# A change to a kernel

A Trainium2 kernel in raw Bass. Each change is traced through the code before it is run; then its result is given, and at the end why.

## The inputs

From the reference program:

~~~python
kernel_name = 'mk_lm_tower_d2_tok_ids256_r4_27cbf0'
~~~

The reference program's inputs, by name, type and shape:

~~~text
x: int32 [64, 256]
L0_tok_emb_2: float32 [125000, 64]
L0_tok_emb_3: float32 [125000, 64]
L0_tok_emb_4: float32 [125000, 64]
L0_attn_gamma: float32 [64]
L0_attn_beta: float32 [64]
L0_attn_Wq: float32 [64, 256]
L0_attn_Wk: float32 [64, 256]
L0_attn_Wv: float32 [64, 256]
L0_attn_Wg: float32 [64, 256]
L0_attn_bg: float32 [256]
L0_attn_Wo: float32 [256, 64]
L0_attn_bo: float32 [64]
L0_ffn_ln1_w: float32 [64]
L0_ffn_ln2_w: float32 [64]
L0_ffn_wq: float32 [64, 64]
L0_ffn_wk: float32 [32, 64]
L0_ffn_wv: float32 [32, 64]
L0_ffn_wo: float32 [64, 64]
L0_ffn_router_w: float32 [8, 64]
L0_ffn_w1: float32 [8, 170, 64]
L0_ffn_w2: float32 [8, 64, 170]
L0_ffn_w3: float32 [8, 170, 64]
L1_attn_W_in: float32 [64, 256]
L1_attn_conv_k: float32 [4, 128]
L1_attn_conv_b: float32 [128]
L1_attn_W_x: float32 [128, 144]
L1_attn_W_dt: float32 [16, 128]
L1_attn_b_dt: float32 [128]
L1_attn_A_log: float32 [128, 64]
L1_attn_D_param: float32 [128]
L1_attn_W_out: float32 [128, 64]
L1_ffn_Wr: float32 [64, 64]
L1_ffn_br: float32 [64]
L1_ffn_W1: float32 [64, 64, 128]
L1_ffn_b1: float32 [64, 128]
L1_ffn_W2: float32 [64, 128, 64]
L1_ffn_b2: float32 [64, 64]
~~~

## The kernel

This version passes the check below. Parts that the changes do not touch are left out, as marked.

~~~python
import math
from contextlib import ExitStack
import concourse.bass as bass
from concourse import mybir
F32 = mybir.dt.float32
BF16 = mybir.dt.bfloat16
I32 = mybir.dt.int32
U32 = mybir.dt.uint32
ALU = mybir.AluOpType
ACT = mybir.ActivationFunctionType
AX_X = mybir.AxisListType.X
P = 128
SEQ, LEN, D = 64, 256, 64
TILES = SEQ * LEN // P
# ... lines 15 to 20 left out
class Kit:
# ... lines 22 to 27 left out
    def sb(self, ctx, name, shape, dt=F32):
        return ctx.enter_context(self.nc.sbuf_tensor(name, shape, dt))
# ... lines 30 to 40 left out
        done, self.used = self.used, []
# ... lines 42 to 62 left out
    def hold(self, eng, sem, value):
        eng.wait_ge(sem, value)
        eng.sem_inc(self.held, 1)
def bcast(ap, n):
    return ap.unsqueeze(2).to_broadcast([ap.shape[0], ap.shape[1], n])
def embed_and_logits(nc, kit, a, H, YT, LOGITS):
    G = 8
    STEPS = TILES // G
    with ExitStack() as c:
        sb = lambda n, s, d=F32: kit.sb(c, n, s, d)
# ... lines 73 to 127 left out
        def _(dve):
# ... lines 129 to 133 left out
            dve.sem_inc(gath_free, 2)
# ... lines 135 to 165 left out
            with dve.Fori(0, STEPS // 2) as i:
                for b in range(2):
# ... lines 168 to 184 left out
                    dve.tensor_reduce(st[:, 2], sq[:], AX_X, ALU.add).then_inc(ssum, 1)
# ... lines 186 to 195 left out
        def _(act):
            act.wait_ge(w_in, 48)
            act.wait_ge(cleared, 4)
            with act.Fori(0, STEPS) as i:
                kit.hold(act, ssum, i + 1)
                act.activation(st[:, 1], st[:, 2], ACT.Sqrt, bias=eps2[:], scale=(1 + LN_EPS) / D).then_inc(root, 1)
                kit.hold(act, t_done, i + 1)
                act.activation(yt[:], ps_t[:], ACT.Identity, bias=gb[:, 1:2], scale=gb[:, 0:1]).then_inc(yt_ready, 1)
                act.activation(YT[:, bass.ds(i * 4, 4), :], ps_t[:], ACT.Identity, bias=gb[:, 1:2], scale=gb[:, 0:1]).then_inc(yt_ready, 1)
                for p in range(4):
                    kit.hold(act, proj, i * 4 + p + 1)
                    act.activation(qk[:, p % 2, 0, :], ps_qk[:, p % 2, 0, :], ACT.Copy).then_inc(q_out, 1)
# ... lines 208 to 240 left out
def row_softmax(nc, kit, a, LOGITS, MIX):
    scale = 1.0 / (32 ** 0.5) / (LEN ** 0.5)
    with ExitStack() as c:
        sb = lambda n, s, d=F32: kit.sb(c, n, s, d)
# ... lines 245 to 256 left out
        def _(dve):
# ... lines 258 to 260 left out
            dve.tensor_tensor(prob[:], LOGITS[:], bcast(st[:, 0], SEQ), ALU.subtract).then_inc(lmax, 1)
# ... lines 262 to 274 left out
        def _(act):
            act.wait_ge(lmax, 1)
            act.activation(prob[:], prob[:], ACT.Exp, scale=scale).then_inc(expd, 1)
# ... lines 278 to 284 left out
def row_attention_out(nc, kit, a, H, YT, MIX, h1):
    N = TILES // 2
    with ExitStack() as c:
        sb = lambda n, s, d=F32: kit.sb(c, n, s, d)
# ... lines 289 to 305 left out
        o_done, og_out, t_done, ogt_out, h_done, h_out, stored = (sem(n) for n in ("o_done", "og_out", "t_done3", "ogt_out", "h_done", "h_out", "stored3"))
# ... lines 307 to 325 left out
        def _(act):
            def values(i, b):
                kit.hold(act, vg_done, i * 2 + b + 3)
                act.activation(v[:, b], ps_vg[:, b, 0], ACT.Copy).then_inc(v_out, 1)
            def gates(i, b):
                kit.hold(act, gz_out, i * 2 + b + 1)
                act.activation(gz[:, b], gz[:, b], ACT.Sigmoid).then_inc(sig, 1)
            def turned(i, b):
                kit.hold(act, t_done, i * 2 + b + 1)
                act.activation(ogt[:, b].rearrange("p l k t -> p (l k t)"), ps_t[:].rearrange("p l k t -> p (l k t)"), ACT.Copy).then_inc(ogt_out, 1)
# ... lines 336 to 349 left out
        def _(dve):
            dve.sem_inc(vg_done, 2)
# ... lines 352 to 360 left out
            def residual(i):
# ... lines 362 to 365 left out
                dve.tensor_tensor(hh, hh, res[:], ALU.add).then_inc(h_out, 2)
# ... lines 367 to 377 left out
        def _(pe):
# ... lines 379 to 385 left out
            def attend(i, b):
# ... lines 387 to 389 left out
                mm.then_inc(o_done, 1)
            def turn(i, b):
                kit.hold(pe, og_out, i * 2 + b + 1)
                if b == 1:
                    kit.hold(pe, ogt_out, i * 2 + 1)
                for l in range(2):
                    for k in range(2):
                        mm = pe.transpose(ps_t[:, l, k, :], og[:, b, l, 128 * k:128 * k + 128], ident[:])
                mm.then_inc(t_done, 1)
# ... lines 399 to 434 left out
def causal_attention(nc, kit, a, h1, H, X2):
    with ExitStack() as c:
        sb = lambda n, s, d=F32: kit.sb(c, n, s, d)
# ... lines 438 to 477 left out
        def need(eng, name, value):
            if not isinstance(value, int) or value > 0:
                kit.hold(eng, s[name], value)
# ... lines 481 to 507 left out
        def _(sp):
# ... lines 509 to 511 left out
            with sp.Fori(0, SEQ) as n:
                kit.hold(sp, s["rows_in"], n * 16 + 16)
                sp.dma_start(H[:, bass.ds(n * 2, 2), :], h1.rearrange("s (two p) d -> p (s two) d", p=P)[:, bass.ds(n * 2, 2), :]).then_inc(s["rows_in"], 16)
# ... lines 515 to 535 left out
        def _(dve):
            dve.memset(wo[:], 0.0).then_inc(s["zeroed"], 1)
            dve.sem_inc(s["rows_in"], 16)
            dve.sem_inc(s["o_out"], 1)
# ... lines 540 to 582 left out
        def _(act):
# ... lines 584 to 587 left out
            def step(b, r, at):
                if at(b, 3):
# ... lines 590 to 592 left out
                    act.activation(ht[:], ps_a[:, 0:LEN], ACT.Copy, scale=ln1[:]).then_inc(s["ht_out"], 1)
                def turned(g, count):
                    need(act, "t_done", b * 3 + g + 1)
                    act.activation(ET[:, g], ps_t[:, 0], ACT.Copy).then_inc(s["t_outa"], 1)
# ... lines 597 to 611 left out
        def _(pe):
# ... lines 613 to 629 left out
            def turn(r, g):
                for h in range(4):
                    mm = pe.transpose(ps_t[:, g % 2, h, :], E[:, r % 2, h, P * g:P * g + P], ident[:])
                mm.then_inc(s["t_done"], 1)
# ... lines 634 to 657 left out
            def step(b, r, at):
# ... lines 659 to 672 left out
                if at(b, -1):
# ... lines 674 to 680 left out
                    mm.then_inc(s["o_done"], 1)
# ... lines 682 to 689 left out
def dense_experts(nc, kit, a, H, X2, xs):
    NE, HID = 8, 170
# ... lines 692 to 703 left out
    with ExitStack() as c:
        sb = lambda n, s, d=F32: kit.sb(c, n, s, d)
# ... lines 706 to 738 left out
        rest = sb("rest5", [P, T, NE])
# ... lines 740 to 755 left out
        names = ("w_in ready sq_ready var_ready fl_ready flt_done flt_out router lg_out gap_ready th_ready w_ready wtt_done wtt_out "
                 "ups gated upped wide wide_out xw_ready hid_p down od_out o_done acc_ready out pad_ready padded").split()
# ... lines 758 to 794 left out
        def _(pool):
# ... lines 796 to 824 left out
            def block_of(i, two=True, three=True):
                for j in range(MIXED):
                    hidden(i, j)
                if two:
# ... lines 829 to 840 left out
            block_of(BLOCKS - 2, two=False, three=False)
            block_of(BLOCKS - 1, two=False, three=False)
        @block.vector
        def _(dve):
            dve.wait_ge(s["w_in"], 16 * LOADS)
            dve.wait_ge(s["ready"], 1)
            dve.sem_inc(s["out"], 1)
            dve.sem_inc(s["gated"], 2)
            dve.sem_inc(s["upped"], 2)
            dve.sem_inc(s["down"], PAIRS + 1)
            dve.sem_inc(s["xw_ready"], 1)
            dve.sem_inc(s["od_out"], 1)
# ... lines 853 to 859 left out
            def variance(n):
                kit.hold(dve, s["sq_ready"], n + 1)
                dve.tensor_reduce(st[:], sq[:], AX_X, ALU.add)
                dve.drain()
                dve.tensor_scalar(var[:], st[:], 1.0 / D, RMS_EPS, ALU.mult, ALU.add).then_inc(s["var_ready"], 1)
            def ranked(n):
# ... lines 866 to 871 left out
                dve.tensor_tensor(gap[:], top[:], bcast(top[:, :, 0], 8), ALU.subtract).then_inc(s["gap_ready"], 1)
# ... lines 873 to 886 left out
            def shares(n):
                dve.tensor_reduce(m[:, 0], es[:, 0], AX_X, ALU.add)
# ... lines 889 to 907 left out
            def parts(n):
                dve.tensor_copy(w3[:, :, 0], wb[:, 0])
                dve.tensor_tensor(rest[:], wt[:], wb[:, 0], ALU.subtract)
                dve.drain()
                dve.tensor_copy(wb[:, 1], rest[:])
                dve.drain()
                dve.tensor_copy(w3[:, :, 1], wb[:, 1])
                dve.tensor_tensor(w3[:, :, 2], rest[:], wb[:, 1], ALU.subtract).then_inc(s["w_ready"], 1)
# ... lines 916 to 924 left out
            def output(i):
                rows = H[:, bass.ds(i * T, T), :]
                kit.hold(dve, s["acc_ready"], i + 1)
                kit.hold(dve, s["o_done"], i + 1)
                dve.tensor_tensor(rows, acc[:], ps_r[:, 0:T * D].rearrange("p (t d) -> p t d", t=T), ALU.add).then_inc(s["out"], 1)
            def block_of(i, b, before=True, after=True, two=True):
                for j in range(CH):
# ... lines 932 to 936 left out
                    if two and j == 1:
# ... lines 938 to 949 left out
            block_of(BLOCKS - 2, 0, two=False)
            block_of(BLOCKS - 1, 1, after=False, two=False)
            output(BLOCKS - 1)
        @block.scalar
        def _(act):
# ... lines 955 to 957 left out
            def flat_at(n, b):
                kit.hold(act, s["flt_done"], n + 1)
                act.activation(flt[:, b], ps_r[:], ACT.Copy, scale=ln2[:]).then_inc(s["flt_out"], 1)
            def curve(n):
                kit.hold(act, s["gap_ready"], n + 1)
                act.activation(th[:], gap[:], ACT.Tanh, scale=0.5).then_inc(s["th_ready"], 1)
            def turned(n, b):
                kit.hold(act, s["wtt_done"], n + 1)
                act.activation(wtt[:, b], ps_r[0:24, :], ACT.Copy).then_inc(s["wtt_out"], 1)
            def gathered(i):
                kit.hold(act, s["down"], (i + 2) * (PAIRS + 1))
                act.activation(od[:], ps_d[:], ACT.Copy).then_inc(s["od_out"], 1)
            def block_of(i, b, before=True, after=True):
                for j in range(CH):
                    r = slice(0, size[j])
                    kit.hold(act, s["ups"], i * CH + j + 1)
                    act.activation(gate[r, j % 4], ps_g[r, (j + b) % 2], ACT.Silu).then_inc(s["gated"], 1)
                    if j in (2, 3, 5):
# ... lines 976 to 978 left out
                        act.activation(wide_s[rm, m], ps_w[rm], ACT.Copy).then_inc(s["wide_out"], 1)
# ... lines 980 to 998 left out
        def _(pe):
# ... lines 1000 to 1012 left out
            def turn_weights(n):
                kit.hold(pe, s["w_ready"], n + 1)
# ... lines 1015 to 1061 left out
            def out_rows(i):
# ... lines 1063 to 1065 left out
                mm.then_inc(s["o_done"], 1)
# ... lines 1067 to 1102 left out
def mamba(nc, kit, a, H, bc_dram):
    CHUNKS, SC = 8, 8
    PIECES = SC // 2
    TC = SC * LEN // P
    CW = SC * LEN
    NS, DI, RANK, TAPS = 64, 128, 16, 4
    GROUP = 4
    with ExitStack() as c:
        sb = lambda n, s, d=F32: kit.sb(c, n, s, d)
        sem = lambda n: kit.sem(c, n)
        ident = sb("ident6", [P, P])
        w_in = sb("w_in6w", [P, 2 * DI])
        wtap = sb("wtap6", [P, TAPS, DI])
        w_x = sb("w_x6", [DI, RANK + 2 * NS])
        w_dt = sb("w_dt6", [RANK, DI])
        wxt = sb("wxt6", [RANK, DI])
        wz = sb("wz6", [DI, DI])
        w_out = sb("w_out6", [DI, D])
        chan = sb("chan6", [DI, 7])
        chant = sb("chant6", [7, DI])
        pick = sb("pick6", [7, TAPS, P])
        A = sb("A6", [DI, NS])
        before = sb("before6", [NS, NS])
        slots = sb("slots6", [NS, NS])
        slots_i = sb("slots_i6", [NS, NS], I32)
# ... lines 1128 to 1150 stand in the diff
        flag = sb("flag6", [NS, 4])
        place = sb("place6", [NS, NS])
        dead = sb("dead6", [NS, DI])
# ... lines 1154 to 1175 stand in the diff
        def flat(ap):
            return ap.rearrange("p a l -> p (a l)")
        def two(p):
            return slice(2 * p, 2 * p + 2)
        def need(eng, name, value):
            if value > 0:
# ... lines 1182 to 1190 stand in the diff
            with eng.Fori(0, NS // GROUP ** 2) as far:
                with eng.If(far * GROUP ** 2 < count):
                    with eng.Fori(0, GROUP) as mid:
                        with eng.If((far * GROUP + mid) * GROUP < count):
                            with eng.Fori(0, GROUP) as near:
                                k = (far * GROUP + mid) * GROUP + near
                                with eng.If(k < count):
                                    body(row, k, done)
        @block.sync
        def _(sp):
            for dst, src in ((ident[:], a["ident"]), (chan[:], a["mb_chan"]), (w_in[0:D], a["mb_win"]), (w_in[D:P], a["mb_win"]),
                             (w_x[:], a["mb_wx"]), (w_dt[:], a["mb_wdt"]), (w_out[:], a["mb_wout"]), (A[:], a["mb_alog"]), (before[:], a["before"])):
                sp.dma_start(dst, src).then_inc(s["w_in"], 16)
            for ch in range(CHUNKS):
                def rows(row, k, done):
                    state = sp.value_load(row[0:1, bass.ds(k, 1)], min_val=0, max_val=NS - 1)
                    for j, dst, name in ((0, Bb, "b"), (1, Cb, "c")):
                        kit.hold(sp, s[name + "_free"], done + k + 1)
                        got = bc_dram[j, bass.ds(state, 1), ch * CW:(ch + 1) * CW]
                        sp.dma_start(flat(dst[:]), got.to_broadcast([DI, CW])).then_inc(s[name + "_in"], 16)
# ... lines 1211 to 1213 left out
                sp.sem_inc(s["todo_read"], 1)
        @block.gpsimd
        def _(pool):
            pool.memset(half[:], -0.5)
            pool.iota(slots_i[:], pattern=[[1, NS]], base=0, channel_multiplier=0)
            pool.iota(index_i[:], pattern=[[0, 1]], base=0, channel_multiplier=1).then_inc(s["consts"], 1)
            pool.drain()
            def roots(n):
                need(pool, "var_ready", n + 1)
                pool.tensor_tensor(rs[:], var[:], half[:], ALU.pow).then_inc(s["rs_ready"], 1)
# ... lines 1224 to 1272 stand in the diff
                    need(act, "yg_ready", (n - 1) * PIECES + p + 1)
                    act.activation(Gt[:, two(p)], ps_c[p][:], ACT.Silu).then_inc(s["g_out"], 1)
            def store(n, p):
                need(act, "bc_out", n * PIECES + p + 1)
                at = n * CW + p * 2 * LEN
                act.dma_start(bc_dram.rearrange("j n w -> (j n) w")[:, at:at + 2 * LEN], flat(bc[:, p % 2])).then_inc(stored[p % 2], 16)
            def mixes(n):
                need(act, "flag_ready", n - 1)
                for p in range(PIECES):
                    need(act, "bc_done", n * PIECES + p + 1)
                    use = n * (PIECES // 2) + p // 2
                    if use > 0:
                        act.wait_ge(stored[p % 2], 16 * use)
                    act.activation(last[:, n % 2, two(p)], ps_z[p % 2][:, :, LEN - 1], ACT.Copy)
                    act.activation(bc[:, p % 2], ps_z[p % 2][:], ACT.Copy).then_inc(s["bc_out"], 1)
                    if p > 0:
                        store(n, p - 1)
                store(n, PIECES - 1)
            def powers(ch):
# ... lines 1292 to 1303 stand in the diff
                need(act, "gate_done", (n - 2) * PIECES)
                for q in range(2):
                    need(act, "xt_done", n * 2 + q + 1)
                    act.activation(xt[:, n % 3, q, :, 3:LEN + 3], ps_t[:], ACT.Copy).then_inc(s["xt_out"], 1)
# ... lines 1308 to 1351 stand in the diff
            dve.wait_ge(s["turned"], 1)
            dve.tensor_copy(wxt[:], ps_f[0:RANK, P:2 * P])
            dve.tensor_copy(chant[:], ps_f[0:7, 0:P]).then_inc(s["weights_ready"], 1)
            dve.wait_ge(s["spread"], 1)
            for tap in range(TAPS):
                dve.tensor_tensor(wtap[:, tap], w_in[:, 0:DI], ps_c[tap][:, 0, 0:DI], ALU.mult)
            dve.tensor_copy(wz[:], ps_f[:, 2 * P:3 * P]).then_inc(s["weights_ready"], 1)
            dve.wait_ge(s["consts"], 3)
# ... lines 1360 to 1363 left out
            def norm(n):
                need(dve, "xt_done", n * 2)
                for q in range(2):
                    tiles = slice(8 * q, 8 * q + 8)
                    rows = H[:, n * TC + 8 * q:n * TC + 8 * q + 8, :].rearrange("p (h i) d -> p i h d", h=2)
                    dve.tensor_reduce(st[:, 0, tiles].rearrange("p (i h) -> p i h", h=2), rows, AX_X, ALU.add)
                dve.drain()
                dve.tensor_scalar(st[:, 1], st[:, 0], 1.0 / D, None, ALU.mult)
                dve.drain()
                for q in range(2):
                    tiles = slice(8 * q, 8 * q + 8)
                    rows = H[:, n * TC + 8 * q:n * TC + 8 * q + 8, :].rearrange("p (h i) d -> p i h d", h=2)
                    mean = st[:, 1, tiles].rearrange("p (i h) -> p i h", h=2).unsqueeze(3).to_broadcast([P, 4, 2, D])
                    dve.tensor_tensor(x[:, tiles].rearrange("p (i h) d -> p i h d", h=2), rows, mean, ALU.subtract)
                dve.drain()
                dve.tensor_tensor(sq[:], x[:], x[:], ALU.mult)
                dve.drain()
                dve.tensor_reduce(st[:, 2], sq[:], AX_X, ALU.add)
                dve.drain()
                dve.tensor_scalar(var[:], st[:, 2], 1.0 / D, LN_EPS, ALU.mult, ALU.add).then_inc(s["var_ready"], 1)
            def scale(n):
                need(dve, "rs_ready", n + 1)
                dve.tensor_tensor(x[:], x[:], bcast(rs[:], D), ALU.mult).then_inc(s["x_ready"], 1)
            def add(ch):
                for g in range(2):
                    need(dve, "o_done", ch * 2 + g + 1)
# ... lines 1390 to 1409 stand in the diff
                need(dve, "cand_done", n + 1)
                dve.tensor_reduce(flag[:, 0:1], ps_f[0:NS, 0:DI], AX_X, ALU.max)
                dve.drain()
                dve.tensor_scalar(flag[:, 2:3], flag[:, 0:1], UNDERFLOW, None, ALU.is_lt)
                dve.drain()
                dve.tensor_scalar(flag[:, 1:2], flag[:, 2:3], -1.0, 1.0, ALU.mult, ALU.add)
                dve.tensor_tensor(lastbc[:], last[0:NS, n % 2], last_c[:], ALU.mult)
# ... lines 1417 to 1461 stand in the diff
        @block.tensor
        def _(pe):
            skip = dict(skip_group_check=True)
            pe.wait_ge(s["w_in"], 144)
            pe.transpose(ps_f[0:7, 0:P], chan[:], ident[:])
            pe.transpose(ps_f[0:RANK, P:2 * P], w_x[:, 0:RANK], ident[:]).then_inc(s["turned"], 1)
            need(pe, "weights_ready", 1)
            pe.matmul(ps_f[:, 2 * P:3 * P], wxt[:], w_dt[:], start=True, stop=True)
            for tap in range(TAPS):
                mm = pe.matmul(ps_c[tap][:, 0, 0:DI], pick[:, tap], chant[:], start=True, stop=True)
            mm.then_inc(s["spread"], 1)
            need(pe, "weights_ready", 2)
            pe.wait_ge(s["consts"], 3)
            side = (slice(0, D), slice(D, P))
# ... lines 1476 to 1482 stand in the diff
            def gates(n):
# ... lines 1484 to 1500 stand in the diff
                need(pe, "flag_ready", n + 1)
                pe.matmul(ps_f[0:NS, 128:129], before[:], flag[:, 1:2], start=True, stop=True)
                pe.matmul(ps_f[:, 192:192 + SC], dead[:], lastbc[:], start=True, stop=True).then_inc(s["rank_done"], 1)
                need(pe, "place_ready", n + 1)
                pe.matmul(ps_f[0:1, 256:256 + NS], index[:], place[:], start=True, stop=True)
                pe.matmul(ps_f[0:1, 256 + NS:257 + NS], flag[:, 1:2], flag[:, 1:2], start=True, stop=True).then_inc(s["list_done"], 1)
            def sizes(n, pieces):
                for p in pieces:
                    if p < 2:
# ... lines 1510 to 1516 stand in the diff
                    need(pe, "xt_out", n * 2 + q)
                    for i in range(4):
                        both = x[:, 8 * q + 2 * i:8 * q + 2 * i + 2, :].rearrange("p h d -> p (h d)")
                        mm = pe.transpose(ps_t[:].rearrange("p a l -> p (a l)")[:, P * i:P * i + P], both, ident[:])
                    mm.then_inc(s["xt_done"], 1)
            def convolve(n):
# ... lines 1523 to 1529 stand in the diff
                            mm = pe.matmul(ps_c[2 * q + h][:], wtap[side[h], tap], xt[side[h], n % 3, q, :, tap:tap + LEN],
                                           start=(tap == 0), stop=(tap == TAPS - 1), **skip)
                            if tap == TAPS - 1:
                                mm.then_inc(s["conv_done"], 1)
            for ch in STEPS:
                if there(ch - 1):
# ... lines 1536 to 1553 stand in the diff
        OWNER = kit.sb(top, "OWNER", [1, PAGES], I32)
        ys = nc.dram_tensor("ys_dram", (2 * P, TILES, D), F32).ap()
        route_and_scatter(nc, kit, a, H, GATE, OWNER, xs)
        run_experts(nc, kit, a, OWNER, xs, ys)
        combine(nc, kit, H, GATE, ys, out)
def route_and_scatter(nc, kit, a, H, GATE, OWNER, xs):
    NE, T = 64, 8
    STEPS = TILES // T
    NB = 4
    ROUND = 2.0 ** 23
    with ExitStack() as c:
        sb = lambda n, s, d=F32: kit.sb(c, n, s, d)
# ... lines 1566 to 1569 left out
        prior = sb("prior9", [P, P], BF16)
        ones = sb("ones9", [P, P], BF16)
        onesf = sb("onesf9", [P, NE])
        iota_i = sb("iota_i9", [P, T, NE], I32)
        iota = sb("iota9", [P, T, NE])
        place_i = sb("place_i9", [P, 2, TILES], I32)
# ... lines 1576 to 1611 left out
        names = ("w_in consts ready ss_ready root_ready x_ready copied xt_done xt_out l_done lg_out both_ready n_done r_done seats_read "
                 "rows_ready all_sent own_in diff_ready exp_done").split()
# ... lines 1614 to 1623 left out
        def _(pool):
            pool.iota(iota_i[:], pattern=[[0, T], [1, NE]], base=0, channel_multiplier=0)
            pool.iota(place_i[:], pattern=[[P * TILES, 2], [1, TILES]], base=0, channel_multiplier=TILES).then_inc(s["consts"], 1)
# ... lines 1627 to 1633 left out
            with pool.Fori(0, STEPS // NB) as i:
                for q in range(NB):
                    scatter(i * NB + q, q)
            for q in range(NB):
                pool.wait_ge(s["scattered"][q], 16 * (STEPS // NB) * 2 * T)
            pool.sem_inc(s["all_sent"], 1)
        @block.scalar
        def _(act):
            act.wait_ge(s["ready"], 1)
            def step(n, b, q):
                kit.hold(act, s["ss_ready"], n + 1)
                act.activation(root[:, b], ss[:, b], ACT.Sqrt, bias=eps2[:], scale=1.0 / D).then_inc(s["root_ready"], 1)
                kit.hold(act, s["xt_done"], n + 1)
                for half_ in range(2):
                    cols = slice(half_ * (T * P // 2), (half_ + 1) * (T * P // 2))
                    w = act.activation(xt[0:D, cols], ps_x[0:D, cols], ACT.Copy)
                w.then_inc(s["xt_out"], 1)
                act.activation(rows[:, q, 1, :, 0:D], rows[:, q, 0, :, 0:D], ACT.Copy).then_inc(s["copied"], 1)
                kit.hold(act, s["l_done"], n + 1)
                act.activation(lg[:, b], ps_l[:, 0:T * NE].rearrange("p (t e) -> p t e", e=NE), ACT.Copy).then_inc(s["lg_out"], 1)
            with act.Fori(0, STEPS // NB) as i:
# ... lines 1655 to 1657 left out
            act.activation(GATE[:, 1], GATE[:, 1], ACT.Exp).then_inc(s["exp_done"], 1)
        @block.vector
        def _(dve):
# ... lines 1661 to 1669 left out
            dve.wait_ge(s["consts"], 1)
# ... lines 1671 to 1674 left out
            def norm(n, b):
                dve.tensor_reduce(st[:, 0], H[:, bass.ds(n * T, T), :], AX_X, ALU.add)
                dve.drain()
                dve.tensor_scalar(st[:, 1], st[:, 0], 1.0 / D, None, ALU.mult)
                dve.drain()
                dve.tensor_tensor(cen[:, b], H[:, bass.ds(n * T, T), :], bcast(st[:, 1], D), ALU.subtract)
                dve.drain()
                dve.tensor_tensor(sq[:], cen[:, b], cen[:, b], ALU.mult)
                dve.drain()
                dve.tensor_reduce(ss[:, b], sq[:], AX_X, ALU.add).then_inc(s["ss_ready"], 1)
# ... lines 1685 to 1710 left out
            def pages(n):
# ... lines 1712 to 1714 left out
                dve.tensor_tensor(over[:], past[:], end[:], ALU.subtract)
# ... lines 1716 to 1724 left out
                dve.tensor_tensor(first[:], upto[:], fresh[:], ALU.subtract)
                dve.tensor_copy(used[:], upto[:, NE - 1:NE])
                dve.drain()
                dve.scalar_tensor_tensor(first[:], first[:], float(P), end[:], ALU.mult, ALU.subtract)
# ... lines 1729 to 1731 left out
            def seats(n, q):
# ... lines 1733 to 1747 left out
                for j in range(2):
                    dve.tensor_reduce(slot_f[:, j], mt[:, j], AX_X, ALU.add)
# ... lines 1750 to 1752 left out
            norm(0, 0)
            normed(0, 0, 0)
            norm(1, 1)
            normed(1, 1, 1)
            def step(i, q, again):
                n = i * NB + q
                choose(n, q % 2, q)
                norm(n + 2, q % 2)
# ... lines 1761 to 1765 left out
            with dve.Fori(1, STEPS // NB - 1) as i:
                for q in range(NB):
                    step(i, q, i if q < 2 else i + 1)
            for q in range(NB):
                i = STEPS // NB - 1
                if q < 2:
                    step(i, q, i)
                else:
                    choose(STEPS - NB + q, q % 2, q)
                    pages(STEPS - NB + q)
                    seats(STEPS - NB + q, q)
            dve.tensor_tensor(GATE[:, 1], L1[:, 1], L1[:, 0], ALU.subtract).then_inc(s["diff_ready"], 1)
# ... lines 1778 to 1786 left out
        def _(pe):
# ... lines 1788 to 1821 left out
            with pe.Fori(1, STEPS // NB) as i:
# ... lines 1823 to 1825 left out
            ranks(STEPS - 1)
def run_experts(nc, kit, a, OWNER, xs, ys):
    NE, HID, T, BUF = 64, 128, 4, 4
    GROUPS = PAGES // T
    with ExitStack() as c:
        sb = lambda n, s, d=F32: kit.sb(c, n, s, d)
# ... lines 1832 to 1836 left out
        bias = sb("bias10", [P, P])
# ... lines 1838 to 1843 left out
        names = "w_in ready t_done to_ready xt_out h_done h_out y_done y_out".split()
# ... lines 1845 to 1862 left out
        def _(act):
            def rows(g, b):
                kit.hold(act, s["t_done"], g + BUF + 1)
                act.activation(xt[0:D, b], ps_x[0:D, b, :], ACT.Copy).then_inc(s["xt_out"], 1)
            def hidden(g, b):
                kit.hold(act, s["h_done"], g + 1)
                act.activation(h[:, b], ps_h[:, b], ACT.Relu).then_inc(s["h_out"], 1)
# ... lines 1870 to 1883 left out
        def _(dve):
            dve.memset(xt[D:D + 1, :, :], 1.0)
            dve.wait_ge(s["w_in"], 16)
            dve.tensor_copy(bias[:], ident[:, D + 1:D + 2].to_broadcast([P, P]))
            dve.drain().then_inc(s["ready"], 1)
            dve.sem_inc(s["t_done"], BUF)
            dve.sem_inc(s["to_ready"], BUF)
            dve.sem_inc(s["y_done"], BUF)
            dve.sem_inc(s["y_out"], 2)
# ... lines 1893 to 1917 left out
        def _(pe):
# ... lines 1919 to 1921 left out
            def turn(use, b):
                kit.hold(pe, s["x_in"][b], use * 16 + 16)
                for t in range(T):
                    mm = pe.transpose(ps_x[0:D, b % 2, P * t:P * t + P], x[:, b, t, 0:D], ident[:])
                mm.then_inc(s["t_done"], 1)
# ... lines 1927 to 1956 left out
def combine(nc, kit, H, GATE, ys, out):
    T = 8
    STEPS = TILES // T
    BUF = 4
    with ExitStack() as c:
        sb = lambda n, s, d=F32: kit.sb(c, n, s, d)
# ... lines 1963 to 1991 left out
        def _(act):
# ... lines 1993 to 1997 left out
            for b in range(BUF):
                act.wait_ge(stored[b], 16 * (STEPS // BUF))
def pad_pages(sp, pad, xs, done):
    for j in range(PAGES // PAD):
        sp.dma_start(xs[j * PAD * P:(j + 1) * PAD * P, :].rearrange("(p r) d -> p (r d)", p=P), pad[:].rearrange("p r d -> p (r d)")).then_inc(done, 16)
# ... lines 2003 to 2006 left out
        kit = Kit(nc, top)
# ... lines 2008 to 2093 left out
~~~

## The check

Each version is built for the chip and then run in the instruction-level simulator with its race detector on. The run must end, and the outputs must be finite and agree with the reference within bounds. A version can fail by a data race, a semaphore race, a deadlock, NaN or inf, wrong values, a read of memory that it has not written, or a refusal by the build. The simulator fills memory that was never written with NaN and refuses most reads of bytes that still belong to an earlier tile.

## Change 1, to the kernel above

~~~diff
--- before.py
+++ after.py
@@ -1128,23 +1128,22 @@
         index = sb("index6", [NS, 1])
         index_i = sb("index_i6", [NS, 1], I32)
         half = sb("half6", [P, TC])
-        keep = sb("keep6", [P, SC, LEN])
+        keep = sb("keep6", [P, LEN])
         sq = sb("sq6", [P, TC, D])
         st = sb("st6", [P, 3, TC])
         var = sb("var6", [P, TC])
         rs = sb("rs6", [P, TC])
         x = sb("x6", [P, TC, D])
         xt = sb("xt6", [P, 3, 2, 2, LEN + 3])
-        u = sb("u6", [DI, 3, SC, LEN])
+        u = sb("u6", [DI, 2, SC, LEN])
         Gt = sb("G6", [DI, SC, LEN])
         bc = sb("bc6", [2 * NS, 2, 2, LEN])
         last = sb("last6", [2 * NS, 2, SC])
         ey = sb("ey6", [DI, SC, LEN])
         lw = sb("lw6", [DI, SC, LEN])
-        rest = sb("rest6", [DI, 2, LEN])
         delta = sb("delta6", [DI, SC, LEN])
-        S = sb("S6", [DI, 2, SC, LEN])
-        Y = sb("Y6", [DI, 2, SC, LEN])
+        S = sb("S6", [DI, SC, LEN])
+        Y = sb("Y6", [DI, SC, LEN])
         last_c = sb("last_c6", [NS, SC])
         least = sb("least6", [DI, 1])
         cand = sb("cand6", [DI, NS])
@@ -1154,22 +1153,23 @@
         lastbc = sb("lastbc6", [NS, SC])
         tail = sb("tail6", [DI, SC])
         todo = sb("todo6", [1, NS + 2])
-        todo_i = sb("todo_i6", [1, 2, NS + 2], I32)
+        todo_i = sb("todo_i6", [1, NS + 2], I32)
         acol = sb("acol6", [DI, 1])
-        tiny = sb("tiny6", [DI, 1])
+        guard = sb("guard6", [DI, 1])
         Bb = sb("Bb6", [DI, SC, LEN])
         Cb = sb("Cb6", [DI, SC, LEN])
         e = sb("e6", [DI, SC, LEN])
-        r = sb("r6", [DI, SC, LEN])
+        w = sb("w6", [DI, SC, LEN])
+        wc = sb("wc6", [DI, SC, LEN])
         V = sb("V6", [DI, SC, LEN])
         ps_c = [kit.ps(c, f"ps_c6{b}", [P, 2, LEN]) for b in range(4)]
         ps_z = [kit.ps(c, f"ps_z6{b}", [P, 2, LEN]) for b in range(2)]
         ps_t = kit.ps(c, "ps_t6", [P, 2, LEN])
         ps_f = kit.ps(c, "ps_f6", [P, 2 * LEN])
         names = ("w_in consts turned spread weights_ready var_ready rs_ready x_ready xt_done xt_out conv_done u_out gate_done g_out "
-                 "bc_done bc_out dt_done z_out ey_ready lw_ready rest_ready delta_free du_ready y_ready "
+                 "bc_done bc_out dt_done z_out ey_ready ey_read lw_ready delta_free y_ready "
                  "cand_ready cand_done flag_ready rank_done place_ready list_done todo_ready todo_read "
-                 "acol_ready e_free e_ready r_ready rc_ready r_free t_ready b_in c_in b_free c_free yg_ready o_done h_out").split()
+                 "acol_ready e_free e_ready w_ready wc_ready wc_free t_ready b_in c_in b_free c_free yg_ready o_done h_out").split()
         s = {n: sem(n + "_6") for n in names}
         stored = [sem(f"bc_stored{b}_6") for b in range(2)]
         block = kit.block(c)
@@ -1182,9 +1182,9 @@
                 eng.wait_ge(s[name], value)
         def there(n):
             return 0 <= n < CHUNKS
-        STEPS = range(-3, CHUNKS + 1)
+        STEPS = range(-2, CHUNKS + 1)
         def live_states(eng, ch, body):
-            row = todo_i[:, ch % 2]
+            row = todo_i[:]
             eng.wait_ge(s["todo_ready"], ch + 1)
             count = eng.value_load(row[0:1, NS:NS + 1], min_val=0, max_val=NS)
             done = eng.value_load(row[0:1, NS + 1:NS + 2], min_val=0, max_val=NS * CHUNKS)
@@ -1224,49 +1224,40 @@
             def products(ch):
                 def one(row, k, done):
                     state = pool.value_load(row[0:1, bass.ds(k, 1)], min_val=0, max_val=NS - 1)
-                    kit.hold(pool, s["e_ready"], done + k + 1)
+                    kit.hold(pool, s["w_ready"], done + k + 1)
                     pool.tensor_copy(acol[:], A[:, bass.ds(state, 1)]).then_inc(s["acol_ready"], 1)
-                    kit.hold(pool, s["b_in"], (done + k + 1) * 16)
-                    pool.tensor_tensor(Bb[:], u[:, ch % 3], Bb[:], ALU.mult).then_inc(s["t_ready"], 1)
                     kit.hold(pool, s["c_in"], (done + k + 1) * 16)
-                    kit.hold(pool, s["r_ready"], done + k + 1)
-                    pool.tensor_tensor(r[:], r[:], Cb[:], ALU.mult).then_inc(s["rc_ready"], 1)
-                    kit.hold(pool, s["rc_ready"], done + k + 1)
+                    kit.hold(pool, s["w_ready"], done + k + 2)
+                    kit.hold(pool, s["t_ready"], done + k + 1)
+                    kit.hold(pool, s["wc_free"], done + k + 1)
+                    pool.tensor_tensor(wc[:], w[:], Cb[:], ALU.mult).then_inc(s["wc_ready"], 1)
+                    kit.hold(pool, s["wc_ready"], done + k + 1)
                     pool.sem_inc(s["c_free"], 1)
-                need(pool, "du_ready", ch + 1)
                 live_states(pool, ch, one)
                 pool.sem_inc(s["todo_read"], 1)
-            def residue(n):
-                for p in range(PIECES):
-                    need(pool, "ey_ready", n * PIECES + p + 1)
-                    pool.tensor_scalar(rest[:], ey[:, two(p)], 1.0, -1.0, ALU.add, ALU.add)
-                    pool.drain()
-                    pool.tensor_tensor(rest[:], ey[:, two(p)], rest[:], ALU.subtract)
-                    pool.drain()
-                    need(pool, "lw_ready", n * PIECES + p + 1)
-                    pool.tensor_tensor(lw[:, two(p)], lw[:, two(p)], rest[:], ALU.add).then_inc(s["rest_ready"], 1)
-                    pool.drain()
             for ch in STEPS:
-                if there(ch + 3):
-                    roots(ch + 3)
+                if there(ch + 2):
+                    roots(ch + 2)
                 if there(ch):
                     products(ch)
-                if there(ch + 2):
-                    residue(ch + 2)
         @block.scalar
         def _(act):
             act.wait_ge(s["w_in"], 144)
             act.wait_ge(s["consts"], 2)
             act.activation(A[:], A[:], ACT.Exp).then_inc(s["consts"], 1)
+            def logs(n):
+                for p in range(PIECES):
+                    need(act, "ey_read", n * PIECES + p + 1)
+                    act.activation(lw[:, two(p)], lw[:, two(p)], ACT.Ln).then_inc(s["lw_ready"], 1)
             def skip_term(n):
+                need(act, "yg_ready", n * PIECES)
+                need(act, "u_out", (n + 1) * PIECES)
+                act.activation(Y[:], u[:, n % 2], ACT.Copy, scale=chan[:, 6:7]).then_inc(s["y_ready"], 1)
+            def convolved(n):
                 need(act, "yg_ready", (n - 1) * PIECES)
-                need(act, "u_out", (n + 1) * PIECES)
-                act.activation(Y[:, n % 2], u[:, n % 3], ACT.Copy, scale=chan[:, 6:7]).then_inc(s["y_ready"], 1)
-            def convolved(n):
-                need(act, "yg_ready", (n - 2) * PIECES)
                 for p in range(PIECES):
                     need(act, "conv_done", n * PIECES + p + 1)
-                    act.activation(u[:, n % 3, two(p)], ps_c[p][:], ACT.Silu, bias=chan[:, 4:5]).then_inc(s["u_out"], 1)
+                    act.activation(u[:, n % 2, two(p)], ps_c[p][:], ACT.Silu, bias=chan[:, 4:5]).then_inc(s["u_out"], 1)
             def gates(n):
                 for p in range(PIECES):
                     need(act, "gate_done", n * PIECES + p + 1)
@@ -1292,12 +1283,9 @@
                 def one(row, k, done):
                     kit.hold(act, s["acol_ready"], done + k + 1)
                     kit.hold(act, s["e_free"], done + k + 1)
-                    act.activation(e[:], S[:, ch % 2], ACT.Exp, scale=acol[:]).then_inc(s["e_ready"], 1)
-                    act.drain()
-                    kit.hold(act, s["r_free"], done + k + 1)
-                    act.activation(r[:], e[:], ACT.Ln, bias=tiny[:])
-                    act.drain()
-                    act.activation(r[:], r[:], ACT.Exp, scale=-1.0).then_inc(s["r_ready"], 1)
+                    act.activation(e[:, :, 1:LEN], delta[:, :, 1:LEN], ACT.Exp, scale=acol[:]).then_inc(s["e_ready"], 1)
+                    kit.hold(act, s["c_free"], done + k + 1)
+                    act.activation(w[:], S[:], ACT.Sigmoid, scale=acol[:], bias=guard[:]).then_inc(s["w_ready"], 1)
                 live_states(act, ch, one)
                 act.sem_inc(s["todo_read"], 1)
             def tokens(n):
@@ -1308,44 +1296,42 @@
             def sizes(n):
                 for p in range(PIECES):
                     need(act, "dt_done", n * PIECES + p + 1)
-                    need(act, "rest_ready", (n - 1) * PIECES + p + 1)
                     need(act, "delta_free", n)
                     act.activation(ey[:, two(p)], ps_z[p % 2][:], ACT.Abs, bias=chan[:, 5:6])
                     act.activation(delta[:, two(p)], ps_z[p % 2][:], ACT.Relu, bias=chan[:, 5:6]).then_inc(s["z_out"], 1)
                     act.drain()
-                    act.activation(ey[:, two(p)], ey[:, two(p)], ACT.Exp, scale=-1.0).then_inc(s["ey_ready"], 1)
-                act.drain()
-                for p in range(PIECES):
-                    act.activation(lw[:, two(p)], ey[:, two(p)], ACT.Ln, bias=1.0).then_inc(s["lw_ready"], 1)
+                    act.activation(ey[:, two(p)], ey[:, two(p)], ACT.Exp, scale=-1.0)
+                    act.drain()
+                    act.activation(lw[:, two(p)], ey[:, two(p)], ACT.Identity, bias=1.0).then_inc(s["ey_ready"], 1)
             for ch in STEPS:
+                if there(ch):
+                    logs(ch)
+                    skip_term(ch)
                 if there(ch + 1):
-                    skip_term(ch + 1)
-                if there(ch + 2):
-                    convolved(ch + 2)
+                    convolved(ch + 1)
                 if there(ch):
                     gates(ch)
-                if there(ch + 2):
-                    mixes(ch + 2)
+                if there(ch + 1):
+                    mixes(ch + 1)
                 if there(ch):
                     powers(ch)
-                if there(ch + 3):
-                    tokens(ch + 3)
                 if there(ch + 2):
-                    sizes(ch + 2)
+                    tokens(ch + 2)
+                if there(ch + 1):
+                    sizes(ch + 1)
         @block.vector
         def _(dve):
             dve.sem_inc(s["b_free"], 1)
             dve.sem_inc(s["c_free"], 1)
             dve.sem_inc(s["e_free"], 1)
-            dve.sem_inc(s["e_ready"], 1)
-            dve.sem_inc(s["r_free"], 1)
+            dve.sem_inc(s["w_ready"], 1)
+            dve.sem_inc(s["wc_free"], 1)
             dve.memset(xt[:], 0.0)
             dve.memset(S[:], 0.0)
-            dve.memset(tiny[:], 1e-12)
+            dve.memset(e[:], 0.0)
+            dve.memset(guard[:], -math.log(1e-12))
             dve.memset(todo[:], 0.0)
-            dve.memset(keep[:], 1.0)
-            dve.drain()
-            dve.memset(keep[:, :, 0:1], 0.0).then_inc(s["consts"], 1)
+            dve.memset(keep[:], 1.0).then_inc(s["consts"], 1)
             dve.wait_ge(s["w_in"], 144)
             for tap in range(TAPS):
                 dve.tensor_copy(pick[:, tap], ident[0:7, tap:tap + 1].to_broadcast([7, P]))
@@ -1390,20 +1376,25 @@
                     rows = H[:, ch * TC + g * (TC // 2):ch * TC + (g + 1) * (TC // 2), :]
                     dve.tensor_tensor(rows, rows, ps_z[g][:].rearrange("p a l -> p (a l)").rearrange("p (t d) -> p t d", d=D), ALU.add).then_inc(s["h_out"], 1)
             def sums(n):
+                for p in range(PIECES):
+                    need(dve, "ey_ready", n * PIECES + p + 1)
+                    dve.scalar_tensor_tensor(ey[:, two(p)], lw[:, two(p)], -1.0, ey[:, two(p)], ALU.add, ALU.subtract).then_inc(s["ey_read"], 1)
+                dve.drain()
+                for p in range(PIECES):
+                    dve.tensor_tensor(delta[:, two(p)], delta[:, two(p)], ey[:, two(p)], ALU.subtract)
                 need(dve, "y_ready", n + 1)
                 for p in range(PIECES):
-                    need(dve, "rest_ready", n * PIECES + p + 1)
+                    need(dve, "lw_ready", n * PIECES + p + 1)
                     dve.tensor_tensor(delta[:, two(p)], delta[:, two(p)], lw[:, two(p)], ALU.add)
                     dve.drain()
-                    d = dve.tensor_tensor(u[:, n % 3, two(p)], delta[:, two(p)], u[:, n % 3, two(p)], ALU.mult)
+                    dve.tensor_tensor(u[:, n % 2, two(p)], delta[:, two(p)], u[:, n % 2, two(p)], ALU.mult)
                     for j in (2 * p, 2 * p + 1):
-                        w = dve.tensor_tensor_scan(S[:, n % 2, j, LEN - 2::-1], keep[:, 0, 1:LEN], delta[:, j, :0:-1], 0.0, ALU.mult, ALU.add)
-                d.then_inc(s["du_ready"], 1)
-                w.then_inc(s["delta_free"], 1)
+                        last_sum = dve.tensor_tensor_scan(S[:, j, LEN - 2::-1], keep[:, 1:LEN], delta[:, j, :0:-1], 0.0, ALU.mult, ALU.add)
+                last_sum.then_inc(s["delta_free"], 1)
                 dve.drain()
             def alive(n, meanwhile):
                 dve.tensor_copy(last_c[:], last[NS:2 * NS, n % 2])
-                dve.tensor_reduce(least[:], S[:, n % 2, :, LEN - 2], AX_X, ALU.min)
+                dve.tensor_reduce(least[:], S[:, :, LEN - 2], AX_X, ALU.min)
                 dve.drain()
                 dve.tensor_scalar(cand[:], A[:], least[:], None, ALU.mult).then_inc(s["cand_ready"], 1)
                 meanwhile()
@@ -1417,45 +1408,44 @@
                 dve.tensor_copy(dead[:], flag[:, 2:3].to_broadcast([NS, DI])).then_inc(s["flag_ready"], 1)
                 need(dve, "rank_done", n + 1)
                 dve.tensor_copy(flag[:, 3:4], ps_f[0:NS, 128:129])
-                dve.tensor_tensor(tail[:], ps_f[:, 192:192 + SC], u[:, n % 3, :, LEN - 1], ALU.mult)
+                dve.tensor_tensor(tail[:], ps_f[:, 192:192 + SC], u[:, n % 2, :, LEN - 1], ALU.mult)
                 dve.drain()
                 dve.tensor_scalar(place[:], slots[:], flag[:, 3:4], flag[:, 1:2], ALU.is_equal, ALU.mult).then_inc(s["place_ready"], 1)
-                dve.tensor_tensor(Y[:, n % 2, :, LEN - 1], Y[:, n % 2, :, LEN - 1], tail[:], ALU.add)
+                dve.tensor_tensor(Y[:, :, LEN - 1], Y[:, :, LEN - 1], tail[:], ALU.add)
                 dve.tensor_tensor(todo[:, NS + 1:NS + 2], todo[:, NS + 1:NS + 2], todo[:, NS:NS + 1], ALU.add)
                 dve.drain()
                 need(dve, "list_done", n + 1)
                 dve.tensor_copy(todo[:, 0:NS + 1], ps_f[0:1, 256:256 + NS + 1])
                 dve.drain()
-                need(dve, "todo_read", 3 * (n - 1))
-                dve.tensor_copy(todo_i[:, n % 2], todo[:]).then_inc(s["todo_ready"], 1)
+                need(dve, "todo_read", 3 * n)
+                dve.tensor_copy(todo_i[:], todo[:]).then_inc(s["todo_ready"], 1)
             def accumulate(ch):
                 def one(row, k, done):
-                    kit.hold(dve, s["t_ready"], done + k + 1)
-                    kit.hold(dve, s["e_ready"], done + k + 2)
-                    dve.tensor_tensor(V[:], Bb[:], e[:], ALU.mult).then_inc(s["e_free"], 1)
+                    kit.hold(dve, s["b_in"], (done + k + 1) * 16)
+                    dve.tensor_tensor(V[:], u[:, ch % 2], Bb[:], ALU.mult).then_inc(s["t_ready"], 1)
                     dve.drain().then_inc(s["b_free"], 1)
-                    dve.tensor_tensor_scan(flat(V[:]), flat(keep[:]), flat(V[:]), 0.0, ALU.mult, ALU.add)
+                    kit.hold(dve, s["e_ready"], done + k + 1)
+                    dve.tensor_tensor_scan(flat(V[:]), flat(e[:]), flat(V[:]), 0.0, ALU.mult, ALU.add).then_inc(s["e_free"], 1)
                     dve.drain()
-                    kit.hold(dve, s["rc_ready"], done + k + 1)
-                    dve.tensor_tensor(V[:], V[:], r[:], ALU.mult).then_inc(s["r_free"], 1)
+                    kit.hold(dve, s["wc_ready"], done + k + 1)
+                    dve.tensor_tensor(V[:], V[:], wc[:], ALU.mult).then_inc(s["wc_free"], 1)
                     dve.drain()
-                    dve.tensor_tensor(Y[:, ch % 2], Y[:, ch % 2], V[:], ALU.add)
+                    dve.tensor_tensor(Y[:], Y[:], V[:], ALU.add)
                     dve.drain()
                 live_states(dve, ch, one)
             def gated(ch):
                 for p in range(PIECES):
                     need(dve, "g_out", ch * PIECES + p + 1)
-                    dve.tensor_tensor(V[:, two(p)], Y[:, ch % 2, two(p)], Gt[:, two(p)], ALU.mult).then_inc(s["yg_ready"], 1)
+                    dve.tensor_tensor(V[:, two(p)], Y[:, two(p)], Gt[:, two(p)], ALU.mult).then_inc(s["yg_ready"], 1)
             for ch in STEPS:
-                if there(ch + 3):
-                    norm(ch + 3)
-                if there(ch - 1):
+                if there(ch):
+                    sums(ch)
+                    alive(ch, lambda: add(ch - 1) if there(ch - 1) else None)
+                elif there(ch - 1):
                     add(ch - 1)
-                if there(ch + 1):
-                    sums(ch + 1)
-                    alive(ch + 1, lambda: scale(ch + 3) if there(ch + 3) else None)
-                elif there(ch + 3):
-                    scale(ch + 3)
+                if there(ch + 2):
+                    norm(ch + 2)
+                    scale(ch + 2)
                 if there(ch):
                     accumulate(ch)
                     gated(ch)
@@ -1476,7 +1466,7 @@
             def out(ch):
                 for g in range(2):
                     need(pe, "yg_ready", ch * PIECES + 2 * g + 2)
-                    need(pe, "z_out", min(ch + 3, CHUNKS) * PIECES - 2 + g + 1)
+                    need(pe, "z_out", min(ch + 2, CHUNKS) * PIECES - 2 + g + 1)
                     for t in range(8):
                         mm = pe.matmul(ps_z[g][:].rearrange("p a l -> p (a l)")[:, D * t:D * t + D], flat(V[:])[:, P * (8 * g + t):P * (8 * g + t) + P], w_out[:], start=True, stop=True)
                     mm.then_inc(s["o_done"], 1)
@@ -1484,17 +1474,17 @@
                 for q in range(2):
                     for h in range(2):
                         p = 2 * q + h
-                        need(pe, "u_out", min(n + 3, CHUNKS) * PIECES - PIECES + p + 1)
+                        need(pe, "u_out", min(n + 2, CHUNKS) * PIECES - PIECES + p + 1)
                         pe.matmul(ps_c[p][:], w_in[side[h], DI:2 * DI], xt[side[h], n % 3, q, :, 3:LEN + 3], start=True, stop=True).then_inc(s["gate_done"], 1)
             def mixes(n):
                 for p in range(PIECES):
                     need(pe, "u_out", n * PIECES + p + 1)
                     if p < 2:
-                        need(pe, "h_out", (n - 3) * 2 + p + 1)
+                        need(pe, "h_out", (n - 2) * 2 + p + 1)
                         need(pe, "z_out", (n - 1) * PIECES + p + 3)
                     else:
                         need(pe, "bc_out", n * PIECES + p - 1)
-                    pe.matmul(ps_z[p % 2][:], w_x[:, RANK:RANK + 2 * NS], u[:, n % 3, two(p)], start=True, stop=True).then_inc(s["bc_done"], 1)
+                    pe.matmul(ps_z[p % 2][:], w_x[:, RANK:RANK + 2 * NS], u[:, n % 2, two(p)], start=True, stop=True).then_inc(s["bc_done"], 1)
             def alive(n):
                 need(pe, "cand_ready", n + 1)
                 pe.transpose(ps_f[0:NS, 0:DI], cand[:], ident[:]).then_inc(s["cand_done"], 1)
@@ -1510,7 +1500,7 @@
                         need(pe, "bc_out", n * PIECES + p + 3)
                     else:
                         need(pe, "z_out", n * PIECES + p - 1)
-                    pe.matmul(ps_z[p % 2][:], wz[:], u[:, n % 3, two(p)], start=True, stop=True).then_inc(s["dt_done"], 1)
+                    pe.matmul(ps_z[p % 2][:], wz[:], u[:, n % 2, two(p)], start=True, stop=True).then_inc(s["dt_done"], 1)
             def turn(n):
                 need(pe, "x_ready", n + 1)
                 for q in range(2):
@@ -1523,7 +1513,7 @@
                 for q in range(2):
                     need(pe, "xt_out", n * 2 + q + 1)
                     for h in range(2):
-                        need(pe, "g_out", (n - 3) * PIECES + 2 * q + h + 1)
+                        need(pe, "g_out", (n - 2) * PIECES + 2 * q + h + 1)
                         need(pe, "u_out", (n - 1) * PIECES + 2 * q + h + 1)
                     for tap in range(TAPS):
                         for h in range(2):
@@ -1536,18 +1526,18 @@
                     out(ch - 1)
                 if there(ch):
                     gates(ch)
+                if there(ch + 1):
+                    mixes(ch + 1)
+                if there(ch):
+                    alive(ch)
+                if there(ch + 1):
+                    sizes(ch + 1, (0, 1))
                 if there(ch + 2):
-                    mixes(ch + 2)
+                    turn(ch + 2)
                 if there(ch + 1):
-                    alive(ch + 1)
+                    sizes(ch + 1, (2, 3))
                 if there(ch + 2):
-                    sizes(ch + 2, (0, 1))
-                if there(ch + 3):
-                    turn(ch + 3)
-                if there(ch + 2):
-                    sizes(ch + 2, (2, 3))
-                if there(ch + 3):
-                    convolve(ch + 3)
+                    convolve(ch + 2)
 def sparse_experts(nc, kit, a, H, xs, out):
     with ExitStack() as top:
         GATE = kit.sb(top, "GATE", [P, 2, TILES])
~~~

### Trace

1. The hunks in order.
- Buffers: `keep` becomes [P, LEN]. `u` goes from 3 to 2 slots, and `S`, `Y` and `todo_i` go to one. `rest`, `r` and `tiny` leave; `guard`, `w` and `wc` arrive.
- Semaphores: `rest_ready`, `du_ready`, `r_ready`, `rc_ready` and `r_free` leave. `ey_read`, `w_ready`, `wc_ready` and `wc_free` arrive.
- `STEPS` starts at -2, and `row = todo_i[:]`.
- Pool: `products` forms `wc = w * Cb`; `residue` goes.
- Scalar: `logs` is new, `powers` writes `e` from `delta` and `w` by Sigmoid, `sizes` ends with Identity, and the order of steps changes.
- Vector: start increments, memsets, `sums`, `alive`, `accumulate`, `gated` and the order of steps change.
- Tensor: indices `n % 2`, wait counts on `u_out`, `z_out`, `h_out`, `g_out`, and the order of steps change.

2. Space. Each [DI, SC, LEN] F32 slot is 8 KiB per partition. `u`, `S` and `Y` give back 24 KiB, and `keep` and `rest` about 9 KiB more. `wc` adds 8 KiB while `w` replaces `r`. The total falls.

3. Do the numbers still mean the same? Before, the sum of `u*B*e` was divided by `e + 1e-12`, with `e = exp(S*acol)`. Now the scan carries `exp(delta*acol)`, so V is that sum divided by E. The factor E/(E+1e-12) equals sigmoid(ln E - ln 1e-12), which is `ACT.Sigmoid, scale=acol[:], bias=guard[:]` with guard = 27.6. Column 0 of `e` stays 0 from `dve.memset(e[:], 0.0)`, because the activation writes only `1:LEN`; the flat scan therefore restarts at each sequence. The softplus correction is `(lw - 1) - ey`, subtracted from `delta`, which is the old `rest` with its sign turned. The algebra agrees.

4. State loop, k = 0, done = 0. Pool waits `w_ready` >= 1, met by the vector start increment, and writes `acol`. Scalar passes `acol_ready` 1 and `e_free` 1, writes `e`, passes `c_free` 1 and writes `w`, so `w_ready` = 2. Vector passes `b_in` 16, writes V, then scans after `e_ready` 1. Pool passes `c_in` 16, `w_ready` 2, `t_ready` 1 and `wc_free` 1, then gives `wc_ready` 1 and `c_free` 2. At k = 1, `acol` is rewritten after `w_ready` 2, when both scalar readers are done. `w` is rewritten after `c_free` 2, `e` after `e_free` 2, and `wc` after `wc_free` 2. Scalar cannot raise `w_ready` before pool has passed its first wait, so no foreign increment can meet that wait.

5. Can the shortened pipeline block? In step -2, turn(0) and convolve(0) pair with tokens(0). In step -1, mixes(0) waits only on `u_out` and `bc_out`, turn(1) needs `xt_out` 3 from tokens(1), and sizes(0) pieces 2 and 3 need `z_out` 1 and 2. In step 0, `sums(0)` needs `ey_ready` 4 from step -1. logs(0) and skip_term(0) answer it. convolved(1) then lets gates(0) pass `u_out` 5 to 8. alive(0) follows mixes(1), and turn(2) waits for tokens(2) after powers(0), which needs nothing further from the tensor engine. In step 1, out(0) needs `z_out` 7 and 8, and mixes(2) needs `h_out` 1 and 2, given by `add(0)` before vector waits on `cand_done` 2. At the end, gates(7) asks for `u_out` 29 to 32 and out(7) for `z_out` 31 and 32, both reached. No cycle shows.

6. Single slots. skip_term(n) waits `yg_ready` n*4 before it overwrites `Y`. convolved(n) waits (n-1)*4, which ends chunk n-2 in `u[:, n % 2]`. `S` is rewritten after `y_ready` n+1, which scalar gives after powers(n-1). `todo_i` is rewritten after `todo_read` 3n, when sync, pool and scalar have all left chunk n-1. `delta` is read by powers(n) and rewritten by sizes(n+1), later on the same scalar queue. These close.

7. PSUM. convolve(2) waits `g_out` 1 to 4 and `u_out` 5 to 8, so both earlier contents of `ps_c` have been read. `ps_z` is covered by the counts in step 5.

8. Vector `sums(0)`, op by op. Loop one writes `ey` for p = 0..3, and `dve.drain()` follows. Loop two runs `dve.tensor_tensor(delta[:, two(p)], delta[:, two(p)], ey[:, two(p)], ALU.subtract)` for p = 0..3, with no increment and no drain after it. Then come `need(dve, "y_ready", n + 1)` and `need(dve, "lw_ready", ... + 1)`, and p = 0 reads and rewrites `delta[:, 0:2]`. What orders this read behind the subtract's write?

9. Do the waits order it? `y_ready` comes from skip_term, which depends on `yg_ready` and `u_out`. `lw_ready` comes from logs, which depends on `ey_read`, raised in loop one. Neither descends from the subtract. For p = 1, 2 and 3 the `dve.drain()` inside the p = 0 trip covers them, so only `delta[:, 0:2]` is open.

10. Does queue order suffice? The Trainium skill's Vector engine page says that the per-op flush does not make a same-engine read after a write safe, and that a semaphore is the ordering. It also reports that one intervening operation removed the stale reads measured; here three stand between, so the values may well come out right. That is a measured timing, not an order expressed in the code. Elsewhere the kernel drains even past an intervening operation: `first`, then `tensor_copy(used...)`, then `dve.drain()`, then `first` again. Scalar likewise waits on its own `u_out` before reading `u`. The pair has no order expressed in the code, and it recurs in all eight chunks.

11. Other vector neighbours. V is drained between product, scan, `wc` product and add. `least` follows the drain at the end of `sums`. The `guard`, `e` and `keep` memsets precede the `consts` increment that scalar awaits. Nothing else is open.

12. Weighing. Values, counts and space hold. The one fault is the undrained read of `delta[:, 0:2]` after the subtract, met on the first `sums(0)`. The forecast is a data race report there; the doubt is whether the detector accepts three operations of distance on one queue.

Verdict before the run: it fails with a data race (chance of passing: 39 in 100).

### Result

The version failed with a data race.

~~~text
RaceCondition: Single-core race (core 0)
READ(delta6) without proper synchronization with prior op WRITE(delta6) which is DVE instruction #3268, but this READ is only synchronized with DVE instructions through #3267.
Prior Instruction I-8893 : DVE TensorTensor out=[dt.float32@delta6_set:[[2048, 128], [1, 512]]] in=[dt.float32@delta6_set:[[2048, 128], [1, 512]], dt.float32@ey6_set:[[2048, 128], [1, 512]]] op=AluOpType.subtract 
Current Instruction I-8899 : DVE TensorTensor wait:S[lw_ready_6]>=1 out=[dt.float32@delta6_set:[[2048, 128], [1, 512]]] in=[dt.float32@delta6_set:[[2048, 128], [1, 512]], dt.float32@lw6_set:[[2048, 128], [1, 512]]] op=AluOpType.add 
~~~

## Trying a fix

Step 8 found this fault. Writer I-8893, DVE #3268, is the p = 0 `ALU.subtract` into `delta6`. Reader I-8899 is the p = 0 `ALU.add`. It waits on `lw_ready_6` >= 1, yet is synchronized only through #3267. A drain after the subtract loop must order them.

~~~diff
--- before.py
+++ after.py
@@ -1383,4 +1383,5 @@
                 for p in range(PIECES):
                     dve.tensor_tensor(delta[:, two(p)], delta[:, two(p)], ey[:, two(p)], ALU.subtract)
+                dve.drain()
                 need(dve, "y_ready", n + 1)
                 for p in range(PIECES):
~~~

The new `dve.drain()` stands after all four subtracts and before the first `lw` addition, so every piece of `delta` is ordered in every chunk. It changes no semaphore count and takes no space. The queue already held only earlier work, so it adds no wait on another engine. The remaining risk is a fault hidden behind this early one, such as a later race in the state loop or a value out of bounds. The printed handshakes recount cleanly, so passing is likely. Chance of passing: 86 in 100.

The patched version failed with a data race.

~~~text
RaceCondition: Single-core race (core 0)
WRITE(delta6) without proper synchronization with prior op READ(delta6) which is Activation instruction #1959, but this WRITE is only synchronized with Activation instructions through #1958.
Prior Instruction I-8674 : ACT Activation out=[dt.float32@e6_set+1:[[2048, 128], [256, 8], [1, 255]]] in=[dt.float32@delta6_set+1:[[2048, 128], [256, 8], [1, 255]], 0, dt.float32@acol6_set:[[1, 128], [1, 1]], 0] func=ActivationFunctionType.Exp  update:S[e_ready_6]++1
Current Instruction I-8694 : ACT Activation out=[dt.float32@delta6_set:[[2048, 128], [1, 512]]] in=[dt.float32@ps_z60_set:[[512, 128], [1, 512]], dt.float32@chan6_set+5:[[7, 128], [1, 1]], 1, 0] func=ActivationFunctionType.Relu  update:S[z_out_6]++1
~~~

### A second try, on top of the first

The first fault is gone; another that it hid now shows. Reader I-8674, Activation #1959, is the Exp in `powers` that reads `delta6` and raises `e_ready_6`. Writer I-8694 is the p = 0 Relu in `sizes`, synchronized only through #1958. Step 6 trusted the queue here. The last state's `e_free` is awaited only at the next state, `c_free` was passed before that state's Sigmoid, and `delta_free` in `sizes(n+1)` counts scans made before these reads. So none of these proves the last read finished. The change set this off by making Exp read `delta` instead of `S`, which scalar never writes. A drain after `live_states` in `powers` supplies the order at the source, once per chunk. The drain inside `sizes` comes after Relu, so it covers only later pieces.

~~~diff
--- before.py
+++ after.py
@@ -1288,4 +1288,5 @@
                     act.activation(w[:], S[:], ACT.Sigmoid, scale=acol[:], bias=guard[:]).then_inc(s["w_ready"], 1)
                 live_states(act, ch, one)
+                act.drain()
                 act.sem_inc(s["todo_read"], 1)
             def tokens(n):
~~~

The drain runs after the state loop of each chunk, so the last Exp has read `delta` before `sizes(ch + 1)` writes it, even when the loop ran no state. No count or space changes, and scalar waits there only for its own issued work. Scalar's other rewrites of `e`, `w`, `ey`, `lw`, `u` and `Y` follow a semaphore chain from their last readers. Wrong values or a race in a left-out line remain possible, but passing is likely. Chance of passing: 82 in 100.

The patched version passed the check.

The run confirms that the two drains together pass; the drain in `sums` alone was the first try and failed on the second pair, while the drain in `powers` was not run without it, nor was either version run on a chip. Both cure their pairs and keep the whole change. The drain in `powers` makes scalar finish its last Sigmoid before `tokens(ch + 2)`, which the `delta` pair does not need. A drain in `sizes` ahead of its loop would also stand between the two `delta` accesses.

## Why change 1 failed

Two rules decide the case, and both are the checker's: on the Vector and Scalar engines, queue order alone synchronizes neither a compute write with a later read, nor a compute read with a later write. Each needs a drain, or a wait that descends from the earlier operation.

Before the change, the add in `sums` was the Vector engine's first write to `delta` there, and it waited on `rest_ready`. Scalar's `powers` read `S`, which only the Vector engine writes, so no later scalar write met that read.

The Vector page agrees with the first rule in that the flush does not make such a read safe, yet measured that one intervening op removed the stale read. Three subtracts stand between here, and for the second pair a Sigmoid and an Abs. Likely only the checker objects; this kernel on a chip was not run.

The trace in hindsight. Steps 8 to 10 decided the first run. The result settles the doubt in step 12: the detector does not accept three operations of distance on one queue.

Step 6 closed the reuse of `delta` by `sizes` with "later on the same scalar queue". That is issue order only, and the second run reported this pair once the first race was gone. Step 10 had applied the stricter rule to the Vector queue; the same question was due for scalar. "The one fault" in step 12 was therefore one of two, though the verdict held. Step 10's view that the "values may well come out right" was not tested.

To carry over. When an update is split into two passes over one buffer, check that a drain, or a wait descending from the first pass's writes, stands before the second pass's first read; waits on other engines' results may predate those writes. When a change makes a compute instruction read a buffer that its engine later rewrites, ask the same of the rewrite: a later place on the same queue does not satisfy the checker.
